# A change to a kernel

A Trainium2 kernel in raw Bass. Each change is traced through the code before it is run; then its result is given, and at the end why.

## The inputs

The reference program's inputs, by name, type and shape:

~~~text
x: float32 [512, 512]
src: int32 [8192]
dst: int32 [8192]
edge_attr_8: float32 [8192, 8]
L0_gnn_Wq: float32 [512, 512]
L0_gnn_bq: float32 [512]
L0_gnn_Wk: float32 [512, 512]
L0_gnn_bk: float32 [512]
L0_gnn_Wv: float32 [512, 512]
L0_gnn_bv: float32 [512]
L0_gnn_Wo: float32 [512, 512]
L0_gnn_bo: float32 [512]
L0_gnn_ln1_g: float32 [512]
L0_gnn_ln1_b: float32 [512]
L0_gnn_ln2_g: float32 [512]
L0_gnn_ln2_b: float32 [512]
L0_gnn_W1: float32 [512, 1024]
L0_gnn_b1: float32 [1024]
L0_gnn_W2: float32 [1024, 512]
L0_gnn_b2: float32 [512]
L1_gnn_W_l: float32 [512, 512]
L1_gnn_b_l: float32 [512]
L1_gnn_W_r: float32 [512, 512]
L1_gnn_gamma: float32 [512]
L1_gnn_beta: float32 [512]
L2_gnn_W1: float32 [512, 1024]
L2_gnn_b1: float32 [1024]
L2_gnn_W2: float32 [1024, 512]
L2_gnn_b2: float32 [512]
L3_gnn_eps: float32 []
L3_gnn_W1: float32 [512, 512]
L3_gnn_b1: float32 [512]
L3_gnn_W2: float32 [512, 512]
L3_gnn_b2: float32 [512]
L3_gnn_gamma: float32 [512]
L3_gnn_beta: float32 [512]
~~~

## The kernel

This version passes the check below. Parts that the changes do not touch are left out, as marked.

~~~python
from collections import namedtuple
from contextlib import ExitStack
import concourse.bass as bass
from concourse import mybir
ALU = mybir.AluOpType
ACT = mybir.ActivationFunctionType
AX = mybir.AxisListType
F32 = mybir.dt.float32
F32R = mybir.dt.float32r
BF16 = mybir.dt.bfloat16
F16 = mybir.dt.float16
I32 = mybir.dt.int32
U16 = mybir.dt.uint16
P = 128
N = 512
D = 512
F = 1024
H = 8
DH = D // H
E = 8192
NT = N // P
FT = F // P
ET = E // P
BW = 14
NBK = -(-N // BW)
KW = H + 1
BROWS = BW * KW
SLOTS = 100
GROUP = 4
NG = SLOTS // GROUP
RING = 2
ACC = 4
# ... lines 33 to 39 left out
HIGHEST = 3e38
UNITS = NT * H // 2
HELD = 8
# ... lines 43 to 51 left out
def gnn_kernel(nc, x, src, dst, bias, eps, cols, rows, wq, wk, wv, wo, w1_0, w2_0,
               wl_t, wr_t, w1_2, w2_2, w1_3t, w2_3t, out):
    ctx = ExitStack()
    with ctx:
        def sb(name, shape, dt=F32):
            return ctx.enter_context(nc.sbuf_tensor(name, shape, dt))
# ... lines 58 to 61 left out
        def sem(name):
            return ctx.enter_context(nc.semaphore(name))
        def k_major(w):
            return w.rearrange("(k p) n -> p k n", p=P)
        ident = sb("ident", [P, P])
        x_sb, x_sb_r = sb_rounded("x_sb", [P, NT, D])
        h_sb, h_sb_r = sb_rounded("h_sb", [P, NT, D])
        z_sb, z_sb_r = sb_rounded("z_sb", [P, NT, D])
# ... lines 70 to 83 left out
        before = sb("before", [P, P])
        loop_i = sb("loop_i", [P, P])
        ones = sb("ones", [P, P])
# ... lines 87 to 95 left out
        rows_u = sb("rows_u", [1, SLOTS], U16)
        rounds_i = sb("rounds_i", [1, 1], I32)
        zero_c = sb("zero_c", [P, 1])
        zero_b = sb("zero_b", [P, 2], BF16)
        top_c = sb("top_c", [H, 1])
        low_col = sb("low_col", [P, NT, H])
        deg = sb("deg", [P, NT])
# ... lines 103 to 108 stand in the diff
        shift = sb("shift", [P, NT])
        bn_mean = sb("bn_mean", [P, NT])
        rsum = sb("rsum", [P, NT, 4])
        dinv_c = sb("dinv_c", [P, NT])
        rcnt_sb = sb("rcnt_sb", [P, N])
        def both(view, full, rounded):
# ... lines 115 to 142 left out
        c2 = wslot[:, 0, :, :]
        by_head = big[:, :, :].rearrange("p (t k) n -> p t k n", k=KW)
        counts = by_head[:, :, H, :]
        warm = ident_b[:, :].unsqueeze(1).broadcast_to([P, N // P, P])
        no_edge = t_sb
        q_hi, q_lo, k_lo = x_sb_r, q_t_r, k_t_r
# ... lines 149 to 161 stand in the diff
        wide_at = both(lambda a: a[:, :, :], wide, wide_r)
        wide_lo = both(lambda a: a[:, 1:3, :, :].rearrange("p s t n -> p (s t) n"), wslot, wslot_r)
        c1_hi, c1_lo = both(lambda a: a[:, :, :], q_t, q_t_r), both(lambda a: a[:, :, :], k_t, k_t_r)
        c2_hi = t_lo
        c2_lo = both(lambda a: a[:, 0, :, :], wslot, wslot_r)
# ... lines 167 to 170 left out
        def colp(name, t):
            a, _ = COLS[name]
            return col[:, a + t:a + t + 1]
        def rowp(name):
            return row_bc[:, ROWS.index(name), :]
        acc = ctx.enter_context(nc.psum_tensor("acc", [P, ACC * N], F32))
        bank = [acc[:, i * N:(i + 1) * N] for i in range(ACC)]
        bank += [ctx.enter_context(nc.psum_tensor(f"bank{i}", [P, N], F32)) for i in range(ACC, 8)]
        S = {name: sem(name) for name in (
# ... lines 180 to 186 left out
            "eps_column", "ln_var", "ln_std", "ln_coef", "h_ready", "z_ready",
            "bias_top", "bias_turned", "bias_column", "bias_spread", "bias_low", "lows_mm", "lows_ready", "weights_exp", "turned", "t_ready",
            "meets_ready", "ranks_mm", "ranks_ready", "ends_mm", "ends_ready", "rounds_ready", "slots_ready", "slots_mm",
            "picks_ready", "rows_ready", "picks_mm", "weights_mm", "weights_read", "round_steps", "built", "pair_mm", "pair_steps",
            "evacuated", "staged", "b_out0", "b_out1", "b_out2", "c2_in", "qkv_mm",
# ... lines 192 to 198 stand in the diff
        parts, made = {}, {"hi_scalar": 0, "lo_vector": 0}
        for name, tiles in (("att", NT), ("ff_in", NT), ("ff_mid", FT), ("h1", NT), ("h1_t", NT), ("mean", NT), ("y", NT),
                            ("gcn_in", NT), ("gcn_mid", FT), ("gcn_out", NT), ("h3", NT), ("gin_in", NT),
                            ("gin_mid", NT)):
            hi_by, lo_by = "scalar", "vector"
# ... lines 204 to 211 left out
        def block_parts(n):
            b = NBK - 1 - n
            first, last = b * BW, min((b + 1) * BW, N)
# ... lines 215 to 223 left out
        def _(sp):
            for t in range(NT):
                sp.dma_start(x_sb[:, t, :], x[t * P:(t + 1) * P, :]).then_inc(S[f"x_in{t}"], 16)
# ... lines 227 to 244 left out
            sp.wait_ge(S["st_mm"], UNITS)
            sp.dma_start(c2, counts).then_inc(S["c2_in"], 16)
            for t in range(NT):
                sp.dma_start(x_sb[:, t, :], x[t * P:(t + 1) * P, :]).then_inc(S["x_again"], 16)
            sp.wait_ge(S["c2_in"], 16)
            sp.wait_ge(S["pv_mm"], 2 * NT)
            def load(name, matrix, half=None):
                to = weights[name][0].full
                if half is not None:
                    to = to[:, half * NT:(half + 1) * NT, :]
                elif matrix.shape[1] == F:
                    to = to.rearrange("p (k a) n -> p k (a n)", a=2)
                sp.dma_start(to, k_major(matrix)).then_inc(S[name + "_in"], 16)
            load("w1_0", w1_0)
            load("w2_0", w2_0)
            sp.wait_ge(S["ff1_mm"], FT)
            load("w_lr", wl_t, 0)
            load("w_lr", wr_t, 1)
            sp.wait_ge(S["ff2_mm"], NT)
# ... lines 264 to 274 left out
        def _(pool):
# ... lines 276 to 280 left out
            nc.gpsimd.affine_select(out=ident[:, :], in_=ident[:, :], compare_op=ALU.not_equal, fill=1.0,
                                    base=0, pattern=[[-1, P]], channel_multiplier=1).then_inc(S["consts"], 1)
            nc.gpsimd.affine_select(out=before[:, :], in_=ones[:, :], compare_op=ALU.is_gt, fill=0.0,
                                    base=0, pattern=[[1, P]], channel_multiplier=-1).then_inc(S["consts"], 1)
# ... lines 285 to 291 left out
        def _(act):
# ... lines 293 to 298 left out
            def ln_std(n, t):
                act.wait_ge(S["ln_var"], n * NT + t + 1)
                nc.scalar.activation(std[:, t:t + 1], mv[:, t, 1:2], ACT.Sqrt, bias=eps_c[:, 0:1]
                                     ).then_inc(S["ln_std"], 1)
            def twice(name, t, whole, hi, source, function, done, between=None, **kw):
                nc.scalar.activation(hi.rounded[:, t, :], source, function, **kw).then_inc(S[parts[name][0]], 1)
                if between:
                    between()
                nc.scalar.activation(whole.full[:, t, :], source, function, **kw).then_inc(S[done], 1)
            def ln_relu_parts(n, name, whole, hi, done, ahead=False):
                for t in range(NT):
                    if t == 0 or not ahead:
                        ln_std(n, t)
                    act.wait_ge(S["ln_coef"], n * NT + t + 1)
                    twice(name, t, whole, hi, x_sb[:, t, :], ACT.Relu, done,
                          between=(lambda: ln_std(n, t + 1)) if ahead and t < NT - 1 else None,
                          bias=shift[:, t:t + 1], scale=rstd[:, t:t + 1])
            def ln_relu(n, to, done):
                for t in range(NT):
                    ln_std(n, t)
                    act.wait_ge(S["ln_coef"], n * NT + t + 1)
                    nc.scalar.activation(to[:, t, :], x_sb[:, t, :], ACT.Relu, bias=shift[:, t:t + 1],
                                         scale=rstd[:, t:t + 1]).then_inc(S[done], 1)
            def weight_hi(name, q):
                part = slice(q * FT // 4, (q + 1) * FT // 4)
                lo, hi = weights[name]
                nc.scalar.copy(hi.rounded[:, part, :], lo.full[:, part, :]).then_inc(S[name + "_hi"], 1)
            def to_t(done, banks, to=t_sb, gain=None, offset=None):
                for t in range(NT):
                    act.wait_ge(S["turned"], done + t + 1)
# ... lines 329 to 331 left out
                    nc.scalar.activation(to[:, t, :], bank[banks + t][:, :], ACT.Identity, **kw
                                         ).then_inc(S["t_ready"], 1)
            act.wait_ge(S["eps_column"], 1)
            act.sem_inc(S["evacuated"], ACC)
            def ln_stds(n):
                act.wait_ge(S["ln_var"], n * NT + NT)
                nc.scalar.activation(std[:, :], mv[:, :, 1], ACT.Sqrt, bias=eps_c[:, 0:1]).then_inc(S["ln_std"], NT)
# ... lines 339 to 344 left out
            nc.scalar.activation(std[:, 0:1], eps_c[:, :], ACT.Sqrt).then_inc(S["scalar_order"], 1)
            act.wait_ge(S["scalar_order"], 2)
            ln_stds(0)
            act.wait_ge(S["ln_coef"], NT)
            for t in range(NT):
                nc.scalar.activation(h_sb[:, t, :], x_sb[:, t, :], ACT.Relu, bias=shift[:, t:t + 1],
                                     scale=rstd[:, t:t + 1]).then_inc(S["h_ready"], 1)
# ... lines 352 to 355 left out
            for b in range(NBK):
# ... lines 357 to 367 left out
                else:
                    nc.scalar.copy(a, zero_c[0:BROWS, :].broadcast_to([BROWS, N])).then_inc(S["evacuated"], 1)
            nc.scalar.activation(std[:, 0:1], zero_c[:, :], ACT.Exp).then_inc(S["scalar_order"], 1)
            def counts_out(t):
                act.wait_ge(S["c2_turned"], t + 1)
# ... lines 373 to 376 left out
            for n in range(UNITS):
# ... lines 378 to 380 left out
                for a in range(2):
                    i, h = 2 * n + a, 2 * (n % 4) + a
                    e = held_e[:, i % HELD, :]
                    act.wait_ge(S["lows_found"], i + 1)
                    nc.scalar.activation(e, e, ACT.Exp, bias=low_col[:, n // 4, h:h + 1], scale=-1.0
                                         ).then_inc(S["e_ready"], 1)
            def hi_part(name, t, hi, source, function=ACT.Copy, **kw):
                nc.scalar.activation(hi.rounded[:, t, :], source, function, **kw).then_inc(S[parts[name][0]], 1)
            act.wait_ge(S["wo_in"], 16)
            for t in range(NT):
                nc.scalar.copy(c1_hi.rounded[:, t, :], t_lo.full[:, t, :]).then_inc(S["wo_hi"], 1)
# ... lines 392 to 397 stand in the diff
                    act.wait_ge(S["w1_0_in"], 16)
# ... lines 399 to 414 stand in the diff
                if f < 4:
                    weight_hi("w2_0", f)
            ln_relu_parts(3, "h1", h_at, z_at, "h_ready")
            for t in range(NT):
                act.wait_ge(S["turned"], 3 * NT + t + 1)
                hi_part("h1_t", t, t_at, bank[4 + t][:, :])
# ... lines 421 to 424 left out
            for q in range(4):
                weight_hi("w1_2", q)
            for t in range(NT):
                act.wait_ge(S["bn_var"], t + 1)
                nc.scalar.activation(std[:, t:t + 1], mv[:, t, 1:2], ACT.Sqrt, bias=eps_c[:, 0:1]
                                     ).then_inc(S["bn_std"], 1)
# ... lines 431 to 437 stand in the diff
            for f in range(FT):
                act.wait_ge(S["gcn1_mm"], f + 1)
                twice("gcn_mid", f, wide_lo, wide_at, bank[f][:, :], ACT.Relu, "gcn1_ready", bias=colp("b1_2", f))
            for t in range(NT):
                act.wait_ge(S["gcn2_mm"], t + 1)
                hi_part("gcn_out", t, spare_at, bank[t][:, :], scale=dinv_c[:, t:t + 1])
# ... lines 444 to 453 left out
        def _(dve):
            order = [0]
            def link(ins):
                order[0] += 1
                ins.then_inc(S["vector_order"], 1)
                dve.wait_ge(S["vector_order"], order[0])
            def mark(ins):
                order[0] += 1
                ins.then_inc(S["vector_order"], 1)
            def settle():
                dve.wait_ge(S["vector_order"], order[0])
            def split_lo(name, t, whole, hi, lo=None, ready=None):
                hi_by, before_hi, lo_by, _ = parts[name]
                dve.wait_ge(S[hi_by], before_hi + t + 1)
                if ready:
                    dve.wait_ge(S[ready[0]], ready[1] + t + 1)
                to = whole if lo is None else lo
                nc.vector.tensor_tensor(to.rounded[:, t, :], whole.full[:, t, :], hi.rounded[:, t, :].bitcast(F32),
                                        ALU.subtract).then_inc(S[lo_by], 1)
            def rest_of(name, t, source, hi, lo, scale=None):
                hi_by, before_hi, lo_by, _ = parts[name]
                dve.wait_ge(S[hi_by], before_hi + t + 1)
                if scale is None:
                    ins = nc.vector.tensor_tensor(lo.rounded[:, t, :], source, hi.rounded[:, t, :].bitcast(F32),
                                                  ALU.subtract)
                else:
                    ins = nc.vector.scalar_tensor_tensor(out=lo.rounded[:, t, :], in0=source, scalar=scale,
# ... lines 481 to 483 left out
            def weight_hi(name, q):
                part = slice(q * FT // 4, (q + 1) * FT // 4)
                lo, hi = weights[name]
                nc.vector.tensor_copy(hi.rounded[:, part, :], lo.full[:, part, :]).then_inc(S[name + "_hi"], 1)
            def weight_lo(name, q, after):
                part = slice(q * FT // 4, (q + 1) * FT // 4)
                lo, hi = weights[name]
                dve.wait_ge(S[name + "_hi"], after)
                nc.vector.tensor_tensor(lo.rounded[:, part, :], lo.full[:, part, :], hi.rounded[:, part, :].bitcast(F32),
                                        ALU.subtract).then_inc(S[name + "_lo"], 1)
            def moments(t, source, done):
                link(nc.vector.bn_stats(stats[:, t, :], source[:, t, :]))
                nc.vector.bn_aggr(mv[:, t, :], stats[:, t, :]).then_inc(S[done], 1)
            def ln_coef(n, t, divided=False):
                c = slice(t, t + 1)
                dve.wait_ge(S["ln_std"], n * NT + t + 1)
                link(nc.vector.reciprocal(rstd[:, c], std[:, c]))
                if divided:
                    link(nc.vector.tensor_tensor(rstd[:, c], rstd[:, c], dinv_c[:, c], ALU.mult))
                nc.vector.scalar_tensor_tensor(out=shift[:, c], in0=mv[:, t, 0:1], scalar=-1.0, in1=rstd[:, c],
                                               op0=ALU.mult, op1=ALU.mult).then_inc(S["ln_coef"], 1)
# ... lines 505 to 612 left out
            def qkv_out(n):
                t = n % NT
                dve.wait_ge(S["qkv_mm"], n + 1)
                if n < 2 * NT:
# ... lines 617 to 620 left out
                    ins = nc.vector.scalar_tensor_tensor(out=lo[:, t, :], in0=bank[4 + t][:, :], scalar=b,
                                                         in1=hi[:, t, :].bitcast(F32), op0=ALU.add,
                                                         op1=ALU.subtract)
                else:
                    ins = nc.vector.tensor_tensor(v_sb[:, t, :, 0:DH],
# ... lines 626 to 689 left out
            def edges_out(m):
                source = bank[4][:, :] if m == 0 else c1[:, m, :]
                dve.wait_ge(*((S["c2_turned"], 1) if m == 0 else (S["c1_ready"], 2 if m == 1 else m + 1)))
                nc.vector.tensor_scalar(no_edge[:, m, :], source, 0.0, NO_EDGE, ALU.is_equal, ALU.mult
                                        ).then_inc(S["no_edge_ready"], 1)
            def lowest(n):
# ... lines 696 to 698 left out
                for a in range(2):
# ... lines 700 to 702 left out
                    nc.vector.tensor_tensor_reduce(
                        out=held_e[:, i % HELD, :], in0=bank[2 * (n % 2) + a][:, :], in1=no_edge[:, m, :],
                        scale=-DH ** -0.5, scalar=HIGHEST, op0=ALU.add, op1=ALU.min,
                        accum_out=low_col[:, m, h:h + 1]).then_inc(S["lows_found"], 1)
# ... lines 707 to 714 left out
            def normalise(j):
                m, half = j // 2, j % 2
                dve.wait_ge(S["pv_mm"], j + 1)
                o = bank[6 + half][:, 0:NT * (DH + 1)].rearrange("p (h d) -> p h d", h=NT)
                link(nc.vector.tensor_single_scalar(rsum[:, half, :], o[:, :, DH], TINY, ALU.max))
                link(nc.vector.reciprocal(rsum[:, half, :], rsum[:, half, :]))
                nc.vector.tensor_tensor(z_sb[:, m, half * (D // 2):(half + 1) * (D // 2)].rearrange(
# ... lines 722 to 727 stand in the diff
                if n + 1 < UNITS:
                    lowest(n + 1)
                weigh(n)
                if n < 3:
                    edges_out(n + 1)
                if n >= 2 and n % 2 == 0:
                    normalise(n // 2 - 1)
                if n in (5, 7, 9, 11):
                    t = n // 2 - 2
                    nc.vector.tensor_reduce(deg[:, t:t + 1], counts[:, t, :], AX.X, ALU.add
# ... lines 738 to 764 stand in the diff
                    link(nc.vector.tensor_tensor(h_sb[:, t, :], bank[4 + t][:, :], h_sb[:, t, :], ALU.add))
                    moments(t, h_sb, "ln_var")
# ... lines 767 to 776 stand in the diff
                if f < 2:
                    for t in (2 * f, 2 * f + 1):
                        link(nc.vector.tensor_tensor(h_sb[:, t, :], h_sb[:, t, :], rowp("b2_0"), ALU.add))
                        if t == 0:
                            dve.wait_ge(S["x_again"], 16 * NT)
                        mark(nc.vector.tensor_tensor(h_sb[:, t, :], h_sb[:, t, :], x_sb[:, t, :], ALU.add))
# ... lines 783 to 791 stand in the diff
                nc.vector.tensor_tensor(c1_lo.rounded[:, t, :], c1[:, t, :], c1_hi.rounded[:, t, :].bitcast(F32),
                                        ALU.subtract).then_inc(S["c1_parts_ready"], 1)
            for t in range(NT):
                dve.wait_ge(S["ff2_mm"], t + 1)
                link(nc.vector.tensor_tensor(x_sb[:, t, :], bank[4 + t][:, :], h_sb[:, t, :], ALU.add))
                moments(t, x_sb, "ln_var")
# ... lines 798 to 818 left out
            for t in range(NT):
                d = slice(t * P, (t + 1) * P)
                mark(nc.vector.tensor_copy(c1_hi.rounded[:, t, d], c1[:, t, d]))
            settle()
            for t in range(NT):
                d = slice(t * P, (t + 1) * P)
                nc.vector.tensor_tensor(c1_lo.rounded[:, t, d], c1[:, t, d], c1_hi.rounded[:, t, d].bitcast(F32),
                                        ALU.subtract).then_inc(S["loops_added"], 1)
# ... lines 827 to 833 stand in the diff
                nc.vector.bn_aggr(mv[:, t, :], stats[:, t, :]).then_inc(S["bn_var"], 1)
# ... lines 835 to 857 stand in the diff
                                        ).then_inc(S["agg2_ready"], 1)
            for t in range(NT):
                split_lo("gcn_in", t, t_lo, t_at, ready=("agg2_ready", 0))
            for f in range(FT):
                split_lo("gcn_mid", f, wide_lo, wide_at, ready=("gcn1_ready", 0))
# ... lines 863 to 875 left out
            for t in range(NT):
                nc.vector.tensor_copy(c2_hi.rounded[:, t, :], c2[:, t, :]).then_inc(S["c2_hi_ready"], 1)
            for t in range(NT):
                dve.wait_ge(S["c2_hi_ready"], t + 1)
                nc.vector.tensor_tensor(c2_lo.rounded[:, t, :], c2[:, t, :], c2_hi.rounded[:, t, :].bitcast(F32),
                                        ALU.subtract).then_inc(S["c2_ready"], 1)
# ... lines 882 to 906 left out
            nc.vector.tensor_copy(one_row, ones[0:1, :]).then_inc(S["b2_rows"], 1)
# ... lines 908 to 912 left out
            for t in range(NT):
# ... lines 914 to 916 left out
                nc.vector.bn_aggr(mv[:, t, :], stats[:, t, :]).then_inc(S["ln_var"], 1)
                dve.wait_ge(S["ln_var"], 6 * NT + t + 1)
                mark(nc.vector.scalar_tensor_tensor(out=z_sb[:, t, :], in0=bank[t][:, :], scalar=mv[:, t, 0:1],
                                                    in1=rowp("gamma3"), op0=ALU.subtract, op1=ALU.mult))
                dve.wait_ge(S["ln_std"], 6 * NT + t + 1)
# ... lines 922 to 926 left out
        def _(pe):
            def tile(ap, t):
                return ap[:, t * P:(t + 1) * P]
            def turn(source, first, done):
                for c in range(NT):
# ... lines 932 to 941 stand in the diff
                        if t == NT - 1:
                            last.then_inc(S[done], 1)
            def halves(hi, lo, n=NT):
                return [(hi.rounded[:, k, :], lo.rounded[:, k, :]) for k in range(n)]
            def reads(name, n=NT):
                hi_by, before_hi, lo_by, before_lo = parts[name]
                return [((S[hi_by], before_hi + k + 1), (S[lo_by], before_lo + k + 1)) for k in range(n)]
            def product_by_row(banks, lhs, rhs, ready, done):
                terms = list(zip(lhs, rhs))
                for n, (a, r) in enumerate(terms):
                    pe.wait_ge(*ready[n][0])
# ... lines 953 to 966 stand in the diff
                        pe.wait_ge(*second)
                    for k, (a, r) in enumerate(terms):
                        if ready and m == 0:
# ... lines 970 to 976 stand in the diff
                        highs(m)
                    if m == 0 and weight_lo:
                        pe.wait_ge(S[weight_lo], 4)
                    for k, (a, r) in enumerate(terms):
                        if ready and m == 0:
                            pe.wait_ge(*ready[k][1])
                        nc.tensor.matmul(bank[b][:, :], tile(a[0], m), r[1], start=False, stop=False)
                        last = nc.tensor.matmul(bank[b][:, :], tile(a[1], m), r[0], start=False,
                                                stop=(k == len(terms) - 1))
                    last.then_inc(S[done], 1)
            def keep_warm(b, n):
                for _ in range(n):
                    nc.tensor.matmul(bank[b][:, :].rearrange("p (a n) -> p a n", a=N // P), ident_b[:, :], warm, start=True, stop=True)
            def weight(name, n=FT):
                pe.wait_ge(S[name + "_hi"], 4)
                lo, hi = weights[name]
                if n == NT:
                    lo, hi = (Place(*(v.rearrange("p (k a) n -> p k (a n)", a=2) for v in a)) for a in (lo, hi))
                return halves(hi, lo, n)
            def product(banks, lhs, rhs, done, ready=None, base=0):
                for m, b in enumerate(banks):
                    for k, (a, r) in enumerate(zip(lhs, rhs)):
                        if ready and m == 0:
                            pe.wait_ge(S[ready], base + k + 1)
                        last = nc.tensor.matmul(bank[b][:, :], tile(a, m), r, start=(k == 0),
                                                stop=(k == len(lhs) - 1))
                    last.then_inc(S[done], 1)
            def ks(a, n=NT):
                return [a[:, k, :] for k in range(n)]
            lo, hi = (0, 1, 2, 3), (4, 5, 6, 7)
# ... lines 1007 to 1020 left out
            def bias_turned():
                pe.wait_ge(S["bias_top"], 1)
                nc.tensor.transpose(bank[6][0:H, 0:ET], bmax[0:ET, :], ident[0:ET, 0:ET]).then_inc(S["bias_turned"], 1)
# ... lines 1024 to 1027 left out
            def pair_table(r, c):
                def column(first):
# ... lines 1030 to 1045 left out
                for h in range(H):
                    if type(r) is int:
                        to = bank[6 + h // 4][:, column(h % 4 * SLOTS)]
                    else:
                        to = chunk_w[:, h * GROUP:(h + 1) * GROUP]
                    last = nc.tensor.matmul(to, att_b[:, h, :], pick[:, c], start=True, stop=True)
# ... lines 1052 to 1055 left out
            def qkv_step(n):
                to, left, right, k = qkv[n]
# ... lines 1058 to 1078 left out
            def zeros(banks):
                for b in banks:
                    last = nc.tensor.matmul(bank[b].rearrange("p (a n) -> p a n", n=P),
# ... lines 1082 to 1094 left out
            for g in range(NG - 1):
                pairs(g, g % RING, held[GROUP * (g % 2):GROUP * (g % 2 + 1)])
                if g == 0:
                    pe.wait_ge(S["t_ready"], NT)
# ... lines 1099 to 1115 left out
            def scores(n):
                m, k = n // 4, n % 4
                if n >= 2:
                    pe.wait_ge(S["lows_found"], 2 * n - 2)
                for i, (left, right) in enumerate(((q_hi, k_hi), (q_hi, k_lo), (q_lo, k_hi))):
                    for a in range(2):
                        r = slice(a * DH, (a + 1) * DH)
                        last = nc.tensor.matmul(bank[2 * (n % 2) + a][:, :], left[r, k, m * P:(m + 1) * P],
                                                right[r, k, :], start=(i == 0), stop=(i == 2))
                last.then_inc(S["st_mm"], 1)
            def e_turn(n):
                for a in range(2):
# ... lines 1128 to 1133 left out
                    for t in range(NT):
                        last = nc.tensor.transpose(tile(bank[4 + a], t), tile(held_e[:, i % HELD, :], t), ident[:, :])
                    last.then_inc(S["e_turned"], 1)
            def weighted(n):
                m, half = n // 4, n % 4 // 2
# ... lines 1139 to 1141 left out
                if n >= 4 and n % 2 == 0:
                    pe.wait_ge(S["att_ready"], n // 2 - 1)
                for a in range(2):
                    h = 2 * (n % 4) + a
                    o = bank[6 + half][:, (h % 4) * (DH + 1):(h % 4 + 1) * (DH + 1)]
                    for t in range(NT):
                        last = nc.tensor.matmul(o, by_head[:, t, h, m * P:(m + 1) * P], v_sb[:, t, h, :],
                                                start=(t == 0), stop=(t == NT - 1))
                if n % 2 == 1:
                    last.then_inc(S["pv_mm"], 1)
# ... lines 1152 to 1155 left out
            pe.wait_ge(S["qkv_ready"], 3 * NT)
            turn(counts, 4, "c2_turned")
            for n in range(UNITS + 1):
                if n < UNITS:
                    e_turn(n)
                if n + 2 < UNITS:
# ... lines 1162 to 1182 stand in the diff
            pe.wait_ge(S["c1_parts_ready"], NT)
            h1, c1s = halves(z_at, spare_at), halves(c1_hi, c1_lo)
            for k in range(NT):
                pe.wait_ge(*reads("h1")[k][0])
                for i in range(2):
# ... lines 1188 to 1192 left out
            for k in range(NT):
                pe.wait_ge(*reads("h1")[k][1])
                for m in range(NT):
                    last = nc.tensor.matmul(bank[m][:, :], tile(h1[k][1], m), c1s[k][0], start=False,
                                            stop=(k == NT - 1))
                    if k == NT - 1:
                        last.then_inc(S["agg1_mm"], 1)
# ... lines 1200 to 1202 left out
            def lin_part(m, left, right, ready, first, done=None):
                to = bank[4 + m][:, :]
                for k in range(NT):
                    if ready:
                        pe.wait_ge(*ready[k][0])
                    nc.tensor.matmul(to, tile(left[k][0], m), right[k][0], start=(first and k == 0), stop=False)
                for k in range(NT):
                    if ready:
                        pe.wait_ge(*ready[k][1])
                    nc.tensor.matmul(to, tile(left[k][0], m), right[k][1], start=False, stop=False)
                    last = nc.tensor.matmul(to, tile(left[k][1], m), right[k][0], start=False,
                                            stop=(not first and k == NT - 1))
                if done:
                    last.then_inc(S[done], 1)
# ... lines 1217 to 1224 stand in the diff
            for m in range(NT):
                lin_part(m, w_lr[NT:], h1_t, None, True)
            pe.wait_ge(S["w_lr_lo"], 4)
            for m in range(NT):
                lin_part(m, w_lr[:NT], mean, reads("mean") if m == 0 else None, False, "lin1_mm")
                if m >= 1:
                    back(m - 1)
            back(NT - 1)
            keep_warm(4, 12)
# ... lines 1234 to 1240 stand in the diff
            product_in_parts(hi, halves(c1_hi, c1_lo), halves(spare_at, z_at), reads("gcn_out"), "agg2b_mm")
            pe.wait_ge(S["c2_ready"], NT)
# ... lines 1243 to 1249 stand in the diff
                nc.tensor.matmul(bank[b][:, :], one_row, b2_rows[1], start=False, stop=False)
            product_in_parts(lo, halves(wide_at, wide_lo), w_3[NT:], reads("gin_mid"), "gin2_mm", started=True)
def kernel(**inputs):
    import numpy as np
    import concourse.bacc as bacc
# ... lines 1255 to 1282 left out
~~~

## The check

Each version is built for the chip and then run in the instruction-level simulator with its race detector on. The run must end, and the outputs must be finite and agree with the reference within bounds. A version can fail by a data race, a semaphore race, a deadlock, NaN or inf, wrong values, a read of memory that it has not written, or a refusal by the build. The simulator fills memory that was never written with NaN and refuses most reads of bytes that still belong to an earlier tile.

## Change 1, to the kernel above

~~~diff
--- before.py
+++ after.py
@@ -103,6 +103,8 @@
         eps_c = sb("eps_c", [P, 1])
         gin_c = sb("gin_c", [P, 1])
         stats = sb("stats", [P, NT, 6])
+        stats2 = sb("stats2", [P, NT, 2, 6])
+        rcnt_c = sb("rcnt_c", [P, NT])
         mv = sb("mv", [P, NT, 2])
         std = sb("std", [P, NT])
         rstd = sb("rstd", [P, NT])
@@ -149,13 +151,14 @@
         k_hi = wslot_r[:, 0, :, :]
         held_e = wide
         rcnt_bc, dinv_bc = rcnt_sb[:, :], iota_f[:, :]
-        diag = rcnt_sb[:, :].rearrange("p (t c) -> p t c", t=NT)
         bn_t = wide[:, NT:, :]
         b2_rows = [k_t_r[0:1, 0, :], k_t_r[0:1, 1, :]]
         one_row = k_t_r[0:1, 2, 0:P]
         h_at = both(lambda a: a[:, :, :], h_sb, h_sb_r)
         z_at = both(lambda a: a[:, :, :], z_sb, z_sb_r)
         t_at = both(lambda a: a[:, :, :], t_sb, t_sb_r)
+        LAST_BANKS = (3, 0, 1, 2)
+        FF1_BANKS = (6, 7, 4, 5, 0, 1, 2, 3)
         spare_at = both(lambda a: a[:, :, :, :].rearrange("p t h d -> p (t h d)")[:, 0:NT * D].rearrange(
             "p (t n) -> p t n", t=NT), v_sb, v_sb_r)
         t_lo = both(lambda a: a[:, 3, :, :], wslot, wslot_r)
@@ -192,7 +195,7 @@
             "qkv_ready",
             "c1_ready", "no_edge_ready", "bv_in", "b_ready", "qk_steps", "st_mm", "lows_found", "e_ready", "e_turned",
             "p_ready", "pv_mm", "x_again", "att_ready", "wo_mm", "ff1_mm",
-            "ff1_ready", "ff2_mm", "deg_mm", "deg_diag", "deg_parts", "deg_std", "deg_ready", "loop_steps", "c2_turned", "c2_ready",
+            "ff1_ready", "ff2_mm", "deg_mm", "deg_diag", "deg_parts", "deg_std", "third_added", "loop_steps", "c2_turned", "c2_ready",
             "agg1_mm", "lin1_mm", "bn_var", "bn_std", "bn_coef", "bn_ready", "back_mm", "y_ready",
             "agg2_mm", "agg2_ready", "gcn1_mm", "gcn1_ready", "gcn2_mm", "gcn2_ready", "agg2b_mm", "agg3_mm",
             "agg3_ready", "gin1_mm", "gin1_ready", "gin2_mm", "b2_rows", "out_ready")}
@@ -392,6 +395,8 @@
             for t in range(NT):
                 act.wait_ge(S["turned"], NT + t + 1)
                 hi_part("att", t, t_at, bank[t][:, :])
+            act.wait_ge(S["deg_parts"], NT)
+            nc.scalar.activation(dinv_c[:, :], deg[:, :], ACT.Sqrt, bias=1.0).then_inc(S["deg_std"], 1)
             for t in range(NT):
                 ln_std(2, t)
                 if t == 0:
@@ -399,16 +404,13 @@
                     weight_hi("w1_0", 0)
                 if t < NT - 1:
                     weight_hi("w1_0", t + 1)
-            nc.scalar.activation(dinv_c[:, :], deg[:, :], ACT.Sqrt, bias=1.0).then_inc(S["deg_std"], 1)
             for t in range(NT):
                 act.wait_ge(S["turned"], 2 * NT + t + 1)
                 hi_part("ff_in", t, t_at, bank[t][:, :], ACT.Identity, bias=colp("ln2_b", t), scale=colp("ln2_g", t))
             to_t(2 * NT, 0, t_lo.full, "ln2_g", "ln2_b")
-            act.wait_ge(S["deg_ready"], 2)
-            nc.scalar.activation(dinv_bc[:, :], dinv_bc[:, :], ACT.Sqrt, bias=1.0).then_inc(S["deg_std"], 1)
             for f in range(FT):
                 act.wait_ge(S["ff1_mm"], f + 1)
-                twice("ff_mid", f, wide_lo, wide_at, bank[(4 + f) % 8][:, :], ACT.Silu, "ff1_ready",
+                twice("ff_mid", f, wide_lo, wide_at, bank[FF1_BANKS[f]][:, :], ACT.Silu, "ff1_ready",
                       bias=colp("b1_0", f))
                 if f == 0:
                     act.wait_ge(S["w2_0_in"], 16)
@@ -431,7 +433,24 @@
                 act.wait_ge(S["bn_coef"], t + 1)
                 nc.scalar.activation(bn_t[:, t, :], bank[4 + t][:, :], ACT.Relu, bias=shift[:, t:t + 1],
                                      scale=rstd[:, t:t + 1]).then_inc(S["bn_ready"], 1)
-            ln_relu_parts(4, "y", z_at, spare_at, "y_ready", ahead=True)
+            def y_hi(t):
+                act.wait_ge(S["ln_coef"], 4 * NT + t + 1)
+                hi_part("y", t, spare_at, x_sb[:, t, :], ACT.Relu, bias=shift[:, t:t + 1], scale=rstd[:, t:t + 1])
+            def y_whole(t):
+                nc.scalar.activation(z_at.full[:, t, :], x_sb[:, t, :], ACT.Relu, bias=shift[:, t:t + 1],
+                                     scale=rstd[:, t:t + 1]).then_inc(S["y_ready"], 1)
+            ln_std(4, 0)
+            y_hi(0)
+            ln_std(4, 1)
+            y_hi(1)
+            ln_std(4, 2)
+            y_whole(0)
+            y_hi(2)
+            ln_std(4, 3)
+            y_whole(1)
+            y_hi(3)
+            y_whole(2)
+            y_whole(3)
             for t in range(NT):
                 act.wait_ge(S["agg2_ready"], t + 1)
                 hi_part("gcn_in", t, t_at, t_lo.full[:, t, :])
@@ -722,6 +741,15 @@
                                             "p (h d) -> p h d", h=NT), o[:, :, 0:DH],
                                         rsum[:, half, :].unsqueeze(2).broadcast_to([P, NT, DH]), ALU.mult
                                         ).then_inc(S["att_ready"], 1)
+            def on_diagonal(to, column):
+                nc.vector.tensor_tensor(to.rearrange("p (t c) -> p t c", t=NT),
+                                        ident[:, :].unsqueeze(1).broadcast_to([P, NT, P]),
+                                        column[:, :].unsqueeze(2).broadcast_to([P, NT, P]), ALU.mult
+                                        ).then_inc(S["deg_diag"], 1)
+            def wo_lo(t):
+                dve.wait_ge(S["wo_hi"], t + 1)
+                nc.vector.tensor_tensor(t_lo.rounded[:, t, :], t_lo.full[:, t, :],
+                                        c1_hi.rounded[:, t, :].bitcast(F32), ALU.subtract).then_inc(S["wo_lo"], 1)
             edges_out(0)
             lowest(0)
             for n in range(UNITS):
@@ -738,27 +766,23 @@
                                             ).then_inc(S["deg_parts"], 1)
                 if n == 13:
                     dve.wait_ge(S["deg_parts"], NT)
-                    nc.vector.tensor_tensor(diag, ident[:, :].unsqueeze(1).broadcast_to([P, NT, P]),
-                                            deg[:, :].unsqueeze(2).broadcast_to([P, NT, P]), ALU.mult
-                                            ).then_inc(S["deg_diag"], 1)
+                    link(nc.vector.tensor_single_scalar(rcnt_c[:, :], deg[:, :], 1.0, ALU.max))
+                    link(nc.vector.reciprocal(rcnt_c[:, :], rcnt_c[:, :]))
+                    on_diagonal(rcnt_bc, rcnt_c)
                 if n == 4:
                     dve.wait_ge(S["rows_in"], 16 * (len(ROWS) - 1))
                 if n in (6, 8, 10, 12):
                     mark(nc.vector.tensor_tensor(h_sb[:, n // 2 - 3, :], h_sb[:, n // 2 - 3, :], rowp("bo"), ALU.add))
+            settle()
+            for t in range(NT - 1):
+                wo_lo(t)
             normalise(UNITS // 2 - 1)
-            dve.wait_ge(S["deg_mm"], 1)
-            nc.vector.tensor_copy(dinv_bc[:, :], bank[0][:, :]).then_inc(S["deg_ready"], 1)
-            settle()
-            for t in range(NT):
-                dve.wait_ge(S["wo_hi"], t + 1)
-                nc.vector.tensor_tensor(t_lo.rounded[:, t, :], t_lo.full[:, t, :],
-                                        c1_hi.rounded[:, t, :].bitcast(F32), ALU.subtract).then_inc(S["wo_lo"], 1)
+            wo_lo(NT - 1)
             for t in range(NT):
                 rest_of("att", t, bank[t][:, :], t_at, c1_lo)
-            dve.wait_ge(S["deg_ready"], 1)
-            nc.vector.tensor_single_scalar(rcnt_bc[:, :], dinv_bc[:, :], 1.0, ALU.max).then_inc(S["deg_ready"], 1)
-            dve.wait_ge(S["deg_ready"], 2)
-            nc.vector.reciprocal(rcnt_bc[:, :], rcnt_bc[:, :]).then_inc(S["rcnt_ready"], 1)
+            dve.wait_ge(S["deg_std"], 1)
+            link(nc.vector.reciprocal(dinv_c[:, :], dinv_c[:, :]))
+            on_diagonal(dinv_bc, dinv_c)
             for t in range(NT + 1):
                 if t < NT:
                     dve.wait_ge(S["wo_mm"], t + 1)
@@ -767,10 +791,14 @@
                 if t >= 1:
                     ln_coef(2, t - 1)
                     ln_plain(2, t - 1, h_sb)
+            dve.wait_ge(S["deg_mm"], 2)
+            nc.vector.tensor_copy(rcnt_bc, bank[4][:, :]).then_inc(S["rcnt_ready"], 1)
+            nc.vector.tensor_copy(dinv_bc, bank[5][:, :]).then_inc(S["dinv_ready"], 1)
+            for q in range(3):
+                weight_lo("w1_0", q, q + 1)
             for t in range(NT):
                 split_lo("ff_in", t, t_lo, t_at, ready=("t_ready", NT))
-            for q in range(4):
-                weight_lo("w1_0", q, q + 1)
+            weight_lo("w1_0", 3, 4)
             for f in range(FT):
                 dve.wait_ge(S["ff1_ready"], f + 1)
                 split_lo("ff_mid", f, wide_lo, wide_at)
@@ -783,9 +811,6 @@
                 elif f < 6:
                     weight_lo("w2_0", f - 2, f - 1)
             settle()
-            dve.wait_ge(S["deg_std"], 2)
-            nc.vector.reciprocal(dinv_bc[:, :], dinv_bc[:, :]).then_inc(S["dinv_ready"], 1)
-            nc.vector.reciprocal(dinv_c[:, :], dinv_c[:, :]).then_inc(S["dinv_ready"], 1)
             dve.wait_ge(S["wo_mm"], NT)
             for t in range(NT):
                 link(nc.vector.tensor_copy(c1_hi.rounded[:, t, :], c1[:, t, :]))
@@ -827,7 +852,7 @@
             for t in range(NT):
                 mark(nc.vector.tensor_tensor(x_sb[:, t, :], x_sb[:, t, :], h_sb[:, t, :], ALU.add))
             settle()
-            for t in range(NT):
+            def bn_coefs(t):
                 c = slice(t, t + 1)
                 dve.wait_ge(S["lin1_mm"], t + 1)
                 link(nc.vector.bn_stats(stats[:, t, :], bank[4 + t][:, :]))
@@ -835,23 +860,54 @@
                 dve.wait_ge(S["bn_var"], t + 1)
                 link(nc.vector.scalar_tensor_tensor(out=bn_mean[:, c], in0=mv[:, t, 0:1], scalar=colp("b_l", t),
                                                     in1=colp("b_l", t), op0=ALU.add, op1=ALU.subtract))
+                link(nc.vector.tensor_single_scalar(bn_mean[:, c], bn_mean[:, c], -1.0, ALU.mult))
                 dve.wait_ge(S["bn_std"], t + 1)
                 link(nc.vector.reciprocal(rstd[:, c], std[:, c]))
                 link(nc.vector.tensor_tensor(rstd[:, c], rstd[:, c], colp("gamma1", t), ALU.mult))
-                link(nc.vector.scalar_tensor_tensor(out=shift[:, c], in0=bn_mean[:, c], scalar=-1.0,
-                                                    in1=rstd[:, c], op0=ALU.mult, op1=ALU.mult))
-                nc.vector.tensor_tensor(shift[:, c], shift[:, c], colp("beta1", t), ALU.add
-                                        ).then_inc(S["bn_coef"], 1)
-                weight_lo("w1_2", t, t + 1)
-            for t in range(NT + 1):
-                if t < NT:
-                    dve.wait_ge(S["back_mm"], t + 1)
-                    link(nc.vector.tensor_tensor(x_sb[:, t, :], bank[t][:, :], x_sb[:, t, :], ALU.add))
-                    moments(t, x_sb, "ln_var")
-                if t >= 1:
-                    ln_coef(4, t - 1, divided=True)
+                nc.vector.scalar_tensor_tensor(out=shift[:, c], in0=rstd[:, c], scalar=bn_mean[:, c],
+                                               in1=colp("beta1", t), op0=ALU.mult, op1=ALU.add
+                                               ).then_inc(S["bn_coef"], 1)
+            def add_column(c):
+                dve.wait_ge(S["back_mm"], c + 1)
+                d = slice(c * P, (c + 1) * P)
+                return nc.vector.tensor_tensor(x_sb[:, :, d], bank[c][:, :].rearrange("p (t n) -> p t n", t=NT),
+                                               x_sb[:, :, d], ALU.add)
+            def half_stats(t, half):
+                return nc.vector.bn_stats(stats2[:, t, half, :], x_sb[:, t, half * (D // 2):(half + 1) * (D // 2)])
+            def add_last(t):
+                dve.wait_ge(S["back_mm"], NT + t)
+                d = slice(D - P, D)
+                return nc.vector.tensor_tensor(x_sb[:, t, d], bank[LAST_BANKS[t]][:, 0:P], x_sb[:, t, d], ALU.add)
+            def ln_moments(t):
+                link(half_stats(t, 1))
+                nc.vector.bn_aggr(mv[:, t, :], stats2[:, t, :, :].rearrange("p a s -> p (a s)")
+                                  ).then_inc(S["ln_var"], 1)
+            weight_lo("w1_2", 0, 1)
+            weight_lo("w1_2", 1, 2)
+            bn_coefs(0)
+            weight_lo("w1_2", 2, 3)
+            bn_coefs(1)
+            mark(add_column(0))
+            bn_coefs(2)
+            link(add_column(1))
+            for t in (0, 1):
+                mark(half_stats(t, 0))
+            bn_coefs(3)
+            add_column(2).then_inc(S["third_added"], 1)
+            for t in (2, 3):
+                mark(half_stats(t, 0))
+            dve.wait_ge(S["third_added"], 1)
+            link(add_last(0))
+            for t in range(NT):
+                ln_moments(t)
+                if t < NT - 1:
+                    mark(add_last(t + 1))
+                ln_coef(4, t, divided=True)
+                if t < NT - 1:
+                    settle()
             for t in range(NT):
                 split_lo("y", t, z_at, spare_at, ready=("y_ready", 0))
+            weight_lo("w1_2", 3, 4)
             for t in range(NT):
                 dve.wait_ge(S["agg2_mm"], t + 1)
                 nc.vector.tensor_tensor(t_lo.full[:, t, :], bank[4 + t][:, :], dinv_bc[:, :], ALU.mult
@@ -932,10 +988,10 @@
                     for t in range(NT):
                         last = nc.tensor.transpose(tile(bank[first + c], t), tile(source[:, t, :], c), ident[:, :])
                     last.then_inc(S[done], 1)
-            def turn_by_row(source, first, ready, base, done, warm=None):
+            def turn_by_row(source, first, ready, base, done, between=None):
                 for t in range(NT):
-                    if warm and t == NT // 2:
-                        keep_warm(warm, 7)
+                    if between and t == NT // 2:
+                        between()
                     pe.wait_ge(S[ready], base + t + 1)
                     for c in range(NT):
                         last = nc.tensor.transpose(tile(bank[first + c], t), tile(source[:, t, :], c), ident[:, :])
@@ -953,14 +1009,15 @@
                     for i in range(2):
                         for m, b in enumerate(banks):
                             nc.tensor.matmul(bank[b][:, :], tile(a[0], m), r[i], start=(n == 0 and i == 0), stop=False)
-                for n, (a, r) in enumerate(terms):
-                    pe.wait_ge(*ready[n][1])
-                    for m, b in enumerate(banks):
+                for m, b in enumerate(banks):
+                    for n, (a, r) in enumerate(terms):
+                        if m == 0:
+                            pe.wait_ge(*ready[n][1])
                         last = nc.tensor.matmul(bank[b][:, :], tile(a[1], m), r[0], start=False,
                                                 stop=(n == len(terms) - 1))
-                        if n == len(terms) - 1:
-                            last.then_inc(S[done], 1)
-            def product_in_parts(banks, lhs, rhs, ready, done, group=1, weight_lo=None, second=None, started=False):
+                    last.then_inc(S[done], 1)
+            def product_in_parts(banks, lhs, rhs, ready, done, group=1, weight_lo=None, second=None, started=False,
+                                 by_tile=0, free={}):
                 terms = list(zip(lhs, rhs))
                 def highs(m):
                     if second and m == NT:
@@ -970,7 +1027,13 @@
                             pe.wait_ge(*ready[k][0])
                         nc.tensor.matmul(bank[banks[m]][:, :], tile(a[0], m), r[0], start=(k == 0 and not started),
                                          stop=False)
-                for m in range(group):
+                for k, (a, r) in enumerate(terms if by_tile else ()):
+                    pe.wait_ge(*ready[k][0])
+                    for m in range(by_tile):
+                        if k == 0 and m in free:
+                            pe.wait_ge(*free[m])
+                        nc.tensor.matmul(bank[banks[m]][:, :], tile(a[0], m), r[0], start=(k == 0), stop=False)
+                for m in range(by_tile, group):
                     highs(m)
                 for m, b in enumerate(banks):
                     if m >= group:
@@ -1162,21 +1225,28 @@
                     scores(n + 2)
                 if n >= 1:
                     weighted(n - 1)
-                if n == UNITS - 1:
-                    pe.wait_ge(S["lows_found"], 2 * UNITS)
-                    pe.wait_ge(S["deg_diag"], 1)
-                    nc.tensor.matmul(bank[0][:, :], ones[:, :], diag.rearrange("p t c -> p (t c)"),
-                                     start=True, stop=True).then_inc(S["deg_mm"], 1)
-            pe.wait_ge(S["deg_ready"], 1)
-            pe.wait_ge(S["att_ready"], 2 * NT)
-            turn(z_sb, 0, "turned")
+            pe.wait_ge(S["lows_found"], 2 * UNITS)
+            for t in range(NT):
+                pe.wait_ge(S["att_ready"], 2 * NT - 1 if t == NT - 1 else 2 * t + 2)
+                for c in range(NT):
+                    if t == NT - 1 and c == NT // 2:
+                        pe.wait_ge(S["att_ready"], 2 * NT)
+                    last = nc.tensor.transpose(tile(bank[c], t), tile(z_sb[:, t, :], c), ident[:, :])
+                    if t == NT - 1:
+                        last.then_inc(S["turned"], 1)
             pe.wait_ge(S["wo_in"], 16)
             pe.wait_ge(S["wo_hi"], NT)
             pe.wait_ge(S["wo_lo"], NT)
             product_in_parts(hi, halves(t_at, c1_lo), halves(c1_hi, t_lo), reads("att"), "wo_mm", group=2)
-            turn_by_row(z_sb, 0, "z_ready", NT, "turned", warm=4)
-            product_in_parts(hi + lo, weight("w1_0", NT), halves(t_at, t_lo), reads("ff_in"), "ff1_mm",
-                             group=FT, weight_lo="w1_0_lo", second=(S["t_ready"], 2 * NT))
+            def degree_rows():
+                pe.wait_ge(S["deg_diag"], 2)
+                for b, diagonal in ((4, rcnt_bc), (5, dinv_bc)):
+                    nc.tensor.matmul(bank[b][:, :], ones[:, :], diagonal, start=True, stop=True
+                                     ).then_inc(S["deg_mm"], 1)
+            turn_by_row(z_sb, 0, "z_ready", NT, "turned", between=degree_rows)
+            product_in_parts(FF1_BANKS, weight("w1_0", NT), halves(t_at, t_lo), reads("ff_in"), "ff1_mm",
+                             group=FT, weight_lo="w1_0_lo", second=(S["t_ready"], 2 * NT), by_tile=NT,
+                             free={2: (S["rcnt_ready"], 1), 3: (S["dinv_ready"], 1)})
             pe.wait_ge(S["ff1_ready"], NT)
             product_in_parts(hi, halves(wide_at, wide_lo, FT), weight("w2_0"), reads("ff_mid", FT), "ff2_mm",
                              weight_lo="w2_0_lo")
@@ -1217,8 +1287,11 @@
             def back(t):
                 pe.wait_ge(S["bn_ready"], t + 1)
                 for c in range(NT):
-                    last = nc.tensor.transpose(tile(bank[c], t), tile(bn_t[:, t, :], c), ident[:, :])
-                    if t == NT - 1:
+                    if t == c == NT - 1:
+                        pe.wait_ge(S["third_added"], 1)
+                    to = tile(bank[t], c) if t < NT - 1 else bank[LAST_BANKS[c]][:, 0:P]
+                    last = nc.tensor.transpose(to, tile(bn_t[:, t, :], c), ident[:, :])
+                    if t == NT - 1 or c == NT - 1:
                         last.then_inc(S["back_mm"], 1)
             pe.wait_ge(S["w_lr_lo"], 2)
             pe.wait_ge(*reads("h1_t")[NT - 1][1])
@@ -1234,7 +1307,7 @@
             pe.wait_ge(S["loops_added"], NT)
             product_by_row(hi, halves(spare_at, z_at), halves(c1_hi, c1_lo), reads("y"), "agg2_mm")
             product_in_parts(lo + hi, weight("w1_2", NT), halves(t_at, t_lo), reads("gcn_in"), "gcn1_mm",
-                             group=NT, weight_lo="w1_2_lo")
+                             group=NT, weight_lo="w1_2_lo", by_tile=NT)
             pe.wait_ge(S["gcn1_ready"], NT)
             product_in_parts(lo, halves(wide_at, wide_lo, FT), weight("w2_2"), reads("gcn_mid", FT), "gcn2_mm",
                              weight_lo="w2_2_lo")
@@ -1243,7 +1316,7 @@
             product_by_row(lo, halves(t_at, h_at), halves(c2_hi, c2_lo), reads("h3"), "agg3_mm")
             w_3 = weight("w_3")
             product_in_parts(hi, w_3[:NT], halves(spare_at, z_at), reads("gin_in"), "gin1_mm",
-                             group=NT, weight_lo="w_3_lo")
+                             group=NT, weight_lo="w_3_lo", by_tile=NT)
             pe.wait_ge(S["b2_rows"], 3)
             for b in lo:
                 nc.tensor.matmul(bank[b][:, :], one_row, b2_rows[0], start=True, stop=False)
~~~

### Trace

1. Hunks in order.
   - New SBUF `stats2` [P,4,2,6] (192 bytes) and `rcnt_c` [P,4] (16 bytes).
   - `diag` goes; `LAST_BANKS` and `FF1_BANKS` come.
   - Semaphore `deg_ready` becomes `third_added`.
   - ACT: degree Sqrt moves after the `att` highs; the row Sqrt goes; ff1 reads `FF1_BANKS[f]`; the `y` loop is unrolled.
   - DVE: `on_diagonal` is used twice; `wo_lo` moves; two PSUM copies produce `rcnt_bc` and `dinv_bc`; `w1_0` and `w1_2` low parts are reordered; batch-norm and layer-norm work is interleaved by columns.
   - PE: `turn_by_row` takes `between`; `product_by_row` runs its low pass by bank; `product_in_parts` gets `by_tile` and `free`; attention turns go by row; `degree_rows` uses banks 4, 5; `back` is re-laid.

2. Degree columns. `deg` is complete at `deg_parts` 4 (n = 5, 7, 9, 11). At n = 13 DVE waits for that, then links max and reciprocal into `rcnt_c` before `on_diagonal(rcnt_bc, rcnt_c)` reads it. ACT waits `deg_parts` NT before its Sqrt into `dinv_c`; DVE waits `deg_std` 1, links the reciprocal, then writes the second diagonal. Every byte of both has a writer before its first read. A ones-matrix product over a diagonal gives each column its single nonzero, so the rows hold 1/max(deg,1) and 1/sqrt(deg+1), as before.

3. Could `wo_lo(0..2)` ahead of `normalise(7)` hang? It waits `wo_hi`, whose ACT copies come before ACT's first `turned` wait and need `wo_in`. The printed copies need nothing from `normalise(7)`; the load line itself is left out. The last `weighted` pair needs `att_ready` 6 at n = 14, and the loop runs `normalise` 0 to 6. No cycle appears.

4. Attention turns. PE waits `lows_found` 32, so DVE has read banks 0–3. Row t waits `att_ready` 2, 4, 6, then 7; the 7 covers columns 0–255 of row 3, used by c = 0, 1. At c = 2 it waits 8. Each c increments `turned` only at t = 3: four in total, as ACT expects.

5. `degree_rows` writes banks 4, 5, recently the `wo_mm` outputs. Does DVE still read them? The call comes at t = 2 before that trip's wait, so PE has passed `z_ready` NT+2. DVE's loop adds bank 4 at t = 0 and links, adds bank 5 at t = 1 and links, and only then does work for normalised row 1. The body of `ln_plain` is left out, but row 1 cannot be ready before its own add. Banks 4, 5 are free. `deg_diag` 2 is met by DVE before that loop, so no cycle.

6. The copies wait `deg_mm` 2, so both diagonals have been read before being overwritten. PE then starts ff1 in banks 6, 7, whose last readers precede `z_ready` NT+4, and takes bank 4 after `rcnt_ready` 1, bank 5 after `dinv_ready` 1. That closes the PSUM collision that the Trainium skill's PSUM page describes for one bank × quadrant. Banks 0–3 come at `highs(4)`, where m == NT waits `t_ready` 2·NT.

7. `dinv_ready` used to reach 2 and now reaches 1. No printed wait asks for 2; lines 798–818 and others are left out. Later DVE reads of the rows no longer need their own wait: PE passes both semaphores, then ff1 and ff2 follow, and DVE waits `ff2_mm`.

8. ff1 consumers. ACT reads banks 6, 7, 4, 5, 0, 1, 2, 3 for f = 0..7, and PE's `ff1_mm` increments follow that order. ff2 starts in banks 4–7 after `ff1_ready` 4, which covers 6, 7, 4, 5. The tiled first pass has start at k == 0 once per bank, in different banks, so no group clears another's bits. The second pass adds both cross terms. `w1_0_lo` still reaches 4.

9. `by_tile` elsewhere. For gcn1, `range(4, 4)` is empty and banks 4–7 use `highs` later. Its first write into banks 0–3 follows `agg2_ready` 1, behind all `add_last` reads on DVE. For gin1, banks 4–7 were consumed before all of `h3`, which agg3 waits for. In `product_by_row`, all low waits fall in m = 0 and every bank still gets every term.

10. `back` layout. For t = 0, 1, 2 bank t, tile c holds node tile c, feature tile t; `add_column(t)` views it as (t n) and adds to `x_sb[:, :, d]`. For t = 3 node tiles 0..3 go to banks 3, 0, 1, 2, columns 0–127, matching `add_last`. Increments: 1, 1, 1, then 4, reaching 7; waits are 1–3 and 4–7.

11. Does t = 3 overwrite banks 0, 1, 2 too early? `back(3)` waits `bn_ready` 4, which needs `bn_coefs(3)`, issued after `link(add_column(1))`; that wait covers the marked `add_column(0)` too. Bank 2 is written at c = 3 only after `third_added` 1. All three close.

12. Cycle check: `lin_part(1)` precedes `back(0)`; DVE needs `lin1_mm` 2 before `add_column(0)`, `lin1_mm` 3 before `add_column(1)`, and `lin1_mm` 4 before `add_column(2)`. PE supplies lin 1, back 0, lin 2, back 1, lin 3, back 2, back 3 with `bn_ready` trailing by one. It advances.

13. Statistics. Half 0 of rows 0, 1 is read after `link(add_column(1))`; rows 2, 3 later. `link(add_last(0))` waits for all marks. Half 1 of row t follows `third_added` and its `add_last`, completed by a `link` wait: its own for row 0, those in `ln_coef` for the later rows. `bn_aggr` then sees two six-value groups of 256, giving the 512-element moments. Overwriting `shift` and `rstd` is safe: `back_mm` 4 implies all four ACT batch-norm reads.

14. ACT `y` order: std 0, hi 0, std 1, hi 1, std 2, whole 0, and so on. DVE's `ln_coef(4, t)` waits only for std t, and ACT's std t+1 waits only for moments t+1. Counts stay 4 each, in row order. The batch-norm shift `rstd * (-mean) + beta` equals the old form.

15. Weighing: no printed line leaves a fault. The riskiest new access is the transpose at t = c = 3 into bank 2 beside `add_column(2)`, closed by `pe.wait_ge(S["third_added"], 1)`. The residue is an unseen wait on `dinv_ready` 2 or an unseen `warm=` call. The forecast is a pass.

Verdict before the run: it passes the check (chance of passing: 82 in 100).

### Result

The version passed the check. It also gave the right result on a Trainium2 chip.

## Why change 1 passed

A near version failed with a data race:

~~~text
PsumBankConflict: PSUM bank conflict (core 0): PE WRITE(acc) and the earlier DVE READ(acc) both use PSUM bank 0, partitions 0-31, and nothing orders them: the earlier instruction is DVE instruction #506 and engine PE is only synchronized with DVE instructions through #505.
Prior Instruction I-1793 : DVE TensorTensor wait:S[back_mm]>=1 out=[dt.float32@x_sb_set:[[2048, 128], [512, 4], [1, 128]]] in=[dt.float32@acc_set:[[2048, 128], [512, 4], [1, 128]], dt.float32@x_sb_set:[[2048, 128], [512, 4], [1, 128]]] op=AluOpType.add  update:S[vector_order]++1
[cut]
~~~

From that version to this one:

~~~diff
--- before.py
+++ after.py
@@ -158,4 +158,5 @@
         z_at = both(lambda a: a[:, :, :], z_sb, z_sb_r)
         t_at = both(lambda a: a[:, :, :], t_sb, t_sb_r)
+        LAST_BANKS = (3, 0, 1, 2)
         FF1_BANKS = (6, 7, 4, 5, 0, 1, 2, 3)
         spare_at = both(lambda a: a[:, :, :, :].rearrange("p t h d -> p (t h d)")[:, 0:NT * D].rearrange(
@@ -195,5 +196,5 @@
             "c1_ready", "no_edge_ready", "bv_in", "b_ready", "qk_steps", "st_mm", "lows_found", "e_ready", "e_turned",
             "p_ready", "pv_mm", "x_again", "att_ready", "wo_mm", "ff1_mm",
-            "ff1_ready", "ff2_mm", "deg_mm", "deg_diag", "deg_parts", "deg_std", "loop_steps", "c2_turned", "c2_ready",
+            "ff1_ready", "ff2_mm", "deg_mm", "deg_diag", "deg_parts", "deg_std", "third_added", "loop_steps", "c2_turned", "c2_ready",
             "agg1_mm", "lin1_mm", "bn_var", "bn_std", "bn_coef", "bn_ready", "back_mm", "y_ready",
             "agg2_mm", "agg2_ready", "gcn1_mm", "gcn1_ready", "gcn2_mm", "gcn2_ready", "agg2b_mm", "agg3_mm",
@@ -870,13 +871,12 @@
                 dve.wait_ge(S["back_mm"], c + 1)
                 d = slice(c * P, (c + 1) * P)
-                return nc.vector.tensor_tensor(x_sb[:, :, d],
-                                               acc[:, :].rearrange("p (t n) -> p t n", t=NT)[:, :, d],
+                return nc.vector.tensor_tensor(x_sb[:, :, d], bank[c][:, :].rearrange("p (t n) -> p t n", t=NT),
                                                x_sb[:, :, d], ALU.add)
             def half_stats(t, half):
                 return nc.vector.bn_stats(stats2[:, t, half, :], x_sb[:, t, half * (D // 2):(half + 1) * (D // 2)])
-            def add_half(t):
+            def add_last(t):
                 dve.wait_ge(S["back_mm"], NT + t)
-                d = slice(D // 2, D)
-                return nc.vector.tensor_tensor(x_sb[:, t, d], bank[t][:, d], x_sb[:, t, d], ALU.add)
+                d = slice(D - P, D)
+                return nc.vector.tensor_tensor(x_sb[:, t, d], bank[LAST_BANKS[t]][:, 0:P], x_sb[:, t, d], ALU.add)
             def ln_moments(t):
                 link(half_stats(t, 1))
@@ -891,13 +891,16 @@
             bn_coefs(2)
             link(add_column(1))
-            mark(half_stats(0, 0))
+            for t in (0, 1):
+                mark(half_stats(t, 0))
             bn_coefs(3)
-            for t in range(1, NT):
+            add_column(2).then_inc(S["third_added"], 1)
+            for t in (2, 3):
                 mark(half_stats(t, 0))
-            link(add_half(0))
+            dve.wait_ge(S["third_added"], 1)
+            link(add_last(0))
             for t in range(NT):
                 ln_moments(t)
                 if t < NT - 1:
-                    mark(add_half(t + 1))
+                    mark(add_last(t + 1))
                 ln_coef(4, t, divided=True)
                 if t < NT - 1:
@@ -1285,5 +1288,8 @@
                 pe.wait_ge(S["bn_ready"], t + 1)
                 for c in range(NT):
-                    last = nc.tensor.transpose(tile(bank[c], t), tile(bn_t[:, t, :], c), ident[:, :])
+                    if t == c == NT - 1:
+                        pe.wait_ge(S["third_added"], 1)
+                    to = tile(bank[t], c) if t < NT - 1 else bank[LAST_BANKS[c]][:, 0:P]
+                    last = nc.tensor.transpose(to, tile(bn_t[:, t, :], c), ident[:, :])
                     if t == NT - 1 or c == NT - 1:
                         last.then_inc(S["back_mm"], 1)
~~~

The weak place is the overlap between DVE adding the turned batch-norm tiles and PE turning the next one. PE issues `back(1)` once `bn_ready` is 2, and that follows only `bn_coefs(1)`; `mark(add_column(0))` comes after it on DVE. So nothing orders `back(1)` behind `add_column(0)`.

The near version wrote `tile(bank[c], t)`, spreading each feature tile over banks 0 to 3, and its `add_column` read `acc` across all four. The message shows that read: a DVE TensorTensor waiting `back_mm` >= 1 with step 512, which is `add_column(0)`. PE writes bank 0 while synchronized only through #505, and the read is #506. The write is likely in `back(1)`.

Here `to = tile(bank[t], c) if t < NT - 1 else bank[LAST_BANKS[c]][:, 0:P]` gives feature tile t its own bank, so `back(1)` writes bank 1 while DVE reads bank 0. The fourth tile starts in bank 3. It reuses banks 0 and 1 behind `link(add_column(1))`, through `bn_coefs(3)` and `bn_ready` 4, and bank 2 behind `pe.wait_ge(S["third_added"], 1)`.

The rule, in the message and the Trainium skill's PSUM page: two engines on one bank and quadrant must be ordered, whatever columns they touch.

The trace in hindsight. The forecast was right. Steps 10 and 11 decided it: the first gives the bank layout and the counts 1 to 7, the second orders the reuse of banks 0, 1 and 2 by `back(3)`. No step's conclusion is false, but step 3 misstates one order: the `wo_hi` copies do not come before ACT's first `turned` wait. `to_t` waits on `turned` and alone raises `t_ready`, and PE needs `t_ready` NT in its pair loop, before the scores. The copies come before the first wait of the attention turns, `turned` NT + 1, which is all that step 3 needs. The trace is incomplete at the place that broke the near version: it never asks whether `back(1)` may run beside `add_column(0)`, and step 15 names only the transpose into bank 2 as riskiest. The separate banks in step 10 close that overlap, though the step uses them for indexing. Step 3 rested on the unprinted load behind `wo_in`, step 5 on the unprinted body of `ln_plain`, step 9 on the unprinted `h3` lines. The pass settles the doubts in step 15 over `dinv_ready` 2 and a `warm=` call.

To carry over. When PE writes tile t+1 while DVE still reads tile t, list the PSUM banks that each instruction touches through its strides; disjoint columns of one bank still need an order. For a reused bank, find the wait that follows its last reader.
